# A change to a kernel

A Trainium2 kernel in raw Bass for eight cores. Each change is traced through the code before it is run; then its result is given, and at the end why.

## The inputs

From the reference program:

~~~python
kernel_name = 'mk_decoder_preln_d1_seqx_r4_b8f7da'
~~~

The reference program's inputs, by name, type and shape, before any split over the cores:

~~~text
x: float32 [8, 256, 256]
itok_S_0_31: int32 [256]
ctx_1024: float32 [8, 256, 256]
L0_attn_WQ: float32 [16, 256, 64]
L0_attn_WK: float32 [16, 256, 64]
L0_attn_WV_down: float32 [16, 256, 64]
L0_attn_WV_up: float32 [16, 64, 256]
L0_ffn_gate_w: float32 [1024, 256]
L0_ffn_up_w: float32 [1024, 256]
L0_ffn_down_w: float32 [256, 1024]
L0_ffn_s_in: float32 [1]
L0_ffn_s_in_down: float32 [1]
~~~

## The kernel

This version passes the check below. Parts that the changes do not touch are left out, as marked.

~~~python
from contextlib import ExitStack
import concourse.bass as bass
from concourse import mybir
ALU = mybir.AluOpType
ACT = mybir.ActivationFunctionType
AX = mybir.AxisListType
F32 = mybir.dt.float32
BF16 = mybir.dt.bfloat16
I32 = mybir.dt.int32
P = 128
CORES = 8
FP4_MAX = 6.0
# ... lines 13 to 19 left out
MAGIC, FLOOR = 15 / 16 * 2.0 ** 22, 1.125
ROOT, BASE = 0.43 * 2.0 ** 11, 70 * 2.0 ** 16
# ... lines 22 to 25 left out
def decoder_layer(nc, x, ctx_t, wkq, wv_down, wv_up, gate_w, up_w, down_w, out):
    S, E = out.shape
# ... lines 28 to 30 left out
    I = IC * P
# ... lines 32 to 34 left out
    HALVES = S // P
    NB_X, NB_H, NB_W = E // BLOCK, I // BLOCK, I * E // P // BLOCK
    GCOLS = HD // GROUPS
    HALF_I = I // 2
    CHUNK = I * E // P // 2
    assert (S, E, H, HALVES, EC, IC, PAIRS) == (256, 256, 16, 2, 2, 8, 8)
    with ExitStack() as stack:
        def sb(name, shape, dt=F32):
            return stack.enter_context(nc.sbuf_tensor(name, shape, dt))
        def sem(name):
            return stack.enter_context(nc.semaphore(name))
        wkq_raw = sb("wkq_raw", [P, GROUPS, 2, EC, GCOLS])
        wv_raw = sb("wv_raw", [P, EC, HD])
        wo_sb = sb("wo_sb", [P, PAIRS, E])
        ctx_sb = sb("ctx_sb", [P, L, EC, E])
# ... lines 50 to 56 stand in the diff
        minus_half = sb("minus_half", [P, HALVES])
        layer_sel = sb("layer_sel", [P, HALVES, L])
        sc = sb("sc", [P, 24])
# ... lines 60 to 64 left out
        xnT = sb("xnT", [P, EC, S])
        xs = sb("xs", [P, HALVES, E])
        res = sb("res", [P, HALVES, E])
        ln_stats = sb("ln_stats", [P, 3, HALVES, 6])
# ... lines 69 to 74 stand in the diff
        kq_prod = sb("kq_prod", [P, PAIRS, S])
        row_min = sb("row_min", [P, HALVES, H])
        row_bias = sb("row_bias", [P, HALVES, H])
# ... lines 78 to 82 left out
        xn2 = sb("xn2", [P, HALVES, E])
        xn2T = sb("xn2T", [P, HALVES, EC, P])
        xn3 = xn2
        xqT = sb("xqT", [P, HALVES, EC, P], BF16)
        hid = T0[:].rearrange("p k j s -> p (k j s)").rearrange("p (h i) -> p h i", h=HALVES)
        h_y = wv_raw
        silu_g = T1[:].rearrange("p f j s -> p (f j s)").rearrange("p (h j i) -> p h j i", h=HALVES, j=2)
        vT = sb("vT", [P, PAIRS, S])
        gateT = sb("gateT", [P, EC, I], BF16)
        upT = sb("upT", [P, EC, I], BF16)
        kq_later = kq[:].rearrange("p k n s -> p (k n s)").bitcast(BF16).rearrange("p (u f) -> p u f", u=4)
        h_m, h_q = (kq_later[:, i].rearrange("p (h i) -> p h i", h=HALVES) for i in range(2))
        hqT = kq_later[:, 2].rearrange("p (h c t) -> p h c t", h=HALVES, c=IC)
        downT = kq_later[:, 3].rearrange("p (c o) -> p c o", c=IC)
        SMALL, S8, INV = 5, 4, 3
        w_y = sb("w_y", [P, 2, CHUNK])
        w_m = sb("w_m", [P, 2, CHUNK], BF16)
        w_s = sb("w_s", [P, 3, SMALL, NB_W])
# ... lines 101 to 103 left out
        x_s = sb("x_s", [P, HALVES, SMALL, NB_X])
        h_s = sb("h_s", [P, SMALL, HALVES, NB_H])
        idx_f = sb("idx_f", [P, 3, HALVES])
        bank = [stack.enter_context(nc.psum_tensor(f"bank{i}", [P, 512], F32)) for i in range(8)]
        xnT_ps = bank[6][:].rearrange("p (c s) -> p c s", c=EC)
        qk_ps = [bank[i][:].rearrange("p (n s) -> p n s", n=2) for i in (0, 1)]
        sc_ps = [bank[i] for i in (2, 3, 4, 5)]
# ... lines 111 to 126 left out
        w_in = [sem(f"{n}_in") for n in ("gate", "up", "down")]
        wv_in, wo_in = sem("wv_in"), sem("wo_in")
        ctx_in = [sem(f"ctx_in{i}") for i in range(2)]
        stored = [sem(f"stored{h}") for h in range(HALVES)]
        rows_ready, attn_zero = sem("rows_ready"), sem("attn_zero")
        const_step, ident_done, const_done, rows_step = sem("const_step"), sem("ident_done"), sem("const_done"), sem("rows_step")
# ... lines 133 to 138 stand in the diff
        xnT_full, xnT_ready = sem("xnT_full"), sem("xnT_ready")
        layer_step = sem("layer_step")
        masks_ready = sem("masks_ready")
        qk_full, kq_ready, prod_ready, diag_full = sem("qk_full"), sem("kq_ready"), sem("prod_ready"), sem("diag_full")
# ... lines 143 to 146 left out
        bias_ready = [sem(f"bias{h}_ready") for h in range(HALVES)]
        exp_done = [sem(f"exp{h}_done") for h in range(HALVES)]
        dg_ready = sem("dg_ready")
        dg_shifted = [sem(f"dg{h}_shifted") for h in range(HALVES)]
# ... lines 151 to 153 left out
        attnT_ready = [sem(f"attnT{h}_ready") for h in range(HALVES)]
        v_full, v_copied = sem("v_full"), sem("v_copied")
        spread_full = [sem(f"spread{h}_full") for h in range(HALVES)]
# ... lines 157 to 162 left out
        amax_done, wmax_all = sem("amax_done"), sem("wmax_all")
# ... lines 164 to 169 left out
        h_m_full = [sem(f"h{h}_m_full") for h in range(HALVES)]
        w_m_ready, w_sum, w_rounded, w_clipped, w_done = sem("w_m_ready"), sem("w_sum"), sem("w_rounded"), sem("w_clipped"), sem("w_done")
        wt_full, wt_copied = sem("wt_full"), sem("wt_copied")
        xq_done = [sem(f"xq{h}_done") for h in range(HALVES)]
        xqT_full = [sem(f"xqT{h}_full") for h in range(HALVES)]
        xqT_ready = [sem(f"xqT{h}_ready") for h in range(HALVES)]
        gate_full = [sem(f"gate{h}_full") for h in range(HALVES)]
# ... lines 177 to 185 stand in the diff
        down_full = [sem(f"down{h}_full") for h in range(HALVES)]
        out_ready = [sem(f"out{h}_ready") for h in range(HALVES)]
        (GS_G, GS_U, GS_D, C_G, C_U, C_D, SC_X, R_X, SC_H, R_H,
# ... lines 189 to 191 left out
        def half_blocks(j):
            return slice(j * NB_H // 2, (j + 1) * NB_H // 2)
        def col(c):
            return sc[:, c:c + 1]
        def blocks_of(ap):
            return ap.rearrange("p (n k) -> p n k", k=BLOCK)
        def spread(ap):
            return ap.unsqueeze(2).to_broadcast([P, ap.shape[1], BLOCK])
        def flat(ap):
            return ap.rearrange("p a b -> p (a b)")
        def chunk(n, f):
            return slice(f * CHUNK, (f + 1) * CHUNK)
        def wq4(n, f):
            return ffn_raw[:, n, chunk(n, f)].bitcast(BF16)[:, 0:CHUNK]
        def heads0(u):
            m, j = divmod(u, 2)
            return slice(4 * m + j, 4 * m + 4, 2)
        def heads1(u):
            m, j = divmod(u, 2)
            return slice(8 * m + j, 8 * m + 8, 2)
        def half_rows(h):
            return slice(h * P, (h + 1) * P)
        block = stack.enter_context(nc.Block())
        @block.sync
        def _(sp):
# ... lines 217 to 226 left out
            for h in range(HALVES):
                sp.wait_ge(out_ready[h], 1)
                sp.dma_start(out[half_rows(h)], res[:, h]).then_inc(stored[h], 16)
# ... lines 230 to 232 left out
        def _(pool):
            nc.gpsimd.memset(ident[:], 0.0).then_inc(const_step, 1)
            nc.gpsimd.memset(tri_neg[:], 0.0).then_inc(const_step, 1)
# ... lines 236 to 238 left out
            nc.gpsimd.affine_select(out=ident[:], in_=ident[:], compare_op=ALU.not_equal, fill=1.0, base=0,
                                    pattern=[[-1, P]], channel_multiplier=1).then_inc(ident_done, 1)
            def rstd(i, h):
                pool.wait_ge(ln_vared[i][h], 1)
                nc.gpsimd.tensor_tensor(ln_rstd[:, i, h:h + 1], ln_var[:, i, h:h + 1], minus_half[:, 0:1], ALU.pow).then_inc(ln_ready[i][h], 1)
# ... lines 244 to 248 left out
            def find_layers():
                pool.wait_ge(x_in_done, 16)
                pool_step(nc.gpsimd.tensor_copy(idx_f[:, 0], idx_i))
                pool_step(nc.gpsimd.tensor_scalar(idx_f[:, 1], idx_f[:, 0], 0.0, float(L), ALU.is_lt, ALU.mult))
                pool_step(nc.gpsimd.tensor_tensor(idx_f[:, 2], idx_f[:, 0], idx_f[:, 1], ALU.add))
# ... lines 254 to 257 left out
            def attention_residual():
                pool.wait_ge(xn_ready[0][1], 1)
                nc.gpsimd.tensor_tensor(flat(xs[:]), flat(x_in[:]), flat(xn[:]), ALU.add).then_inc(xs_ready, 1)
            def product(k):
                pool.wait_ge(kq_ready, k + 1)
                nc.gpsimd.tensor_tensor(kq_prod[:, k], kq[:, k, 0], kq[:, k, 1], ALU.mult).then_inc(prod_ready, 1)
            def weight_quotients(w):
                pool.wait_ge(down_inv_ready, 1)
                pool.wait_ge(w_rounded, w - 1)
                n, f = CHUNKS[w]
                nb = slice(f * NB_W // 2, (f + 1) * NB_W // 2)
                nc.gpsimd.tensor_tensor(blocks_of(w_y[:, w % 2]), blocks_of(ffn_raw[:, n, chunk(n, f)]), spread(w_s[:, n, INV, nb]), ALU.mult).then_inc(w_y_ready, 1)
            def weight_round(w):
                pool.wait_ge(w_m_ready, w + 1)
                nc.gpsimd.tensor_tensor(w_y[:, w % 2], w_y[:, w % 2], w_m[:, w % 2], ALU.add).then_inc(w_sum, 1)
                pool.wait_ge(w_sum, w + 1)
                n, f = CHUNKS[w]
                nc.gpsimd.tensor_tensor(wq4(n, f), w_y[:, w % 2], w_m[:, w % 2], ALU.subtract).then_inc(w_rounded, 1)
            def weight_scale(w):
                pool.wait_ge(w_clipped, w + 1)
                n, f = CHUNKS[w]
# ... lines 279 to 302 stand in the diff
            nc.gpsimd.affine_select(out=pair_sel[:, 1:2], in_=pair_sel[:, 1:2], compare_op=ALU.is_ge, fill=1.0, base=D - 1,
                                    pattern=[[0, 1]], channel_multiplier=-1).then_inc(const_done, 1)
            pool.wait_ge(ident_done, 1)
            nc.gpsimd.tensor_copy(ident_b[:], ident[:]).then_inc(const_done, 1)
            rstd(0, 0)
            rstd(0, 1)
            find_layers()
# ... lines 310 to 346 stand in the diff
            def copy_head_rows():
                act.wait_ge(rows_step, PARTS + 1)
                nc.scalar.copy(head_rows[:], rows_f[:].unsqueeze(2).to_broadcast([PARTS * PART_ROWS, H, D])).then_inc(rows_ready, 1)
            def copy_scores0(u):
# ... lines 351 to 353 left out
                nc.scalar.copy(flat(T0[:, u % 4]), sc_ps[u % 4][:]).then_inc(sc_copied[0], 1)
            def exp0(u):
                act.wait_ge(bias_ready[0], u // 2 + 1)
                for i, h in enumerate(range(H)[heads0(u)]):
                    e = nc.scalar.activation(T0[:, u % 4, i], T0[:, u % 4, i], ACT.Exp, bias=row_bias[:, 0, h:h + 1], scale=-EXP_SCALE,
                                             accum_out=row_sum[:, 0, h:h + 1])
                e.then_inc(exp_done[0], 1)
            def copy_scores1(u):
                act.wait_ge(sc_full[1], u + 1)
                nc.scalar.copy(flat(T1[:, u]), sc_ps[u][:]).then_inc(sc_copied[1], 1)
            def exp1(u):
                act.wait_ge(bias_ready[1], u // 2 + 1)
                for i, h in enumerate(range(H)[heads1(u)]):
                    e = nc.scalar.activation(T1[:, u, i], T1[:, u, i], ACT.Exp, bias=row_bias[:, 1, h:h + 1], scale=-EXP_SCALE,
# ... lines 368 to 372 left out
            def diagonal_exp(h):
                act.wait_ge(dg_shifted[h], 1)
                nc.scalar.activation(dg_t[:, h, 2], dg_t[:, h, 1], ACT.Exp, scale=-EXP_SCALE).then_inc(dg_exp[h], 1)
            def copy_attnT(h):
                act.wait_ge(attnT_full[h], 1)
                nc.scalar.copy(attnT[:, h], attnT_ps[0:PARTS * PART_ROWS, 0:P]).then_inc(attnT_ready[h], 1)
            def copy_weights(w):
                act.wait_ge(wt_full, w + 1)
                n, f = CHUNKS[w]
                if n < 2:
                    m = nc.scalar.copy((gateT, upT)[n][:, :, f * HALF_I:(f + 1) * HALF_I], wt_ps.rearrange("p (c o) -> p c o", c=EC))
                else:
                    m = nc.scalar.copy(downT[:, :, f * P:(f + 1) * P], wt_ps.rearrange("p (i o) -> p i o", o=P))
                m.then_inc(wt_copied, 1)
            def weight_magic(w):
                act.wait_ge(w_y_ready, w + 1)
                nc.scalar.activation(w_m[:, w % 2], w_y[:, w % 2], ACT.Abs, scale=MAGIC).then_inc(w_m_full, 1)
            def x_magic(h):
                act.wait_ge(x_y_ready[h], 1)
                nc.scalar.activation(x_m[:, h], x_y[:, h], ACT.Square, scale=ROOT).then_inc(x_m_full[h], 1)
# ... lines 393 to 400 stand in the diff
            def copy_xqT(h):
                act.wait_ge(xqT_full[h], 1)
                nc.scalar.copy(flat(xqT[:, h]), xqT_ps[:, 0:E]).then_inc(xqT_ready[h], 1)
            def silu(h, j):
                act.wait_ge(gate_full[h], j + 1)
                nc.scalar.activation(silu_g[:, h, j], gate_ps[h][j][:], ACT.Silu, scale=col(C_G)).then_inc(silu_ready[h], 1)
            def copy_hqT(h, j):
                act.wait_ge(hqT_full[h], j + 1)
                half = slice(j * IC // 2, (j + 1) * IC // 2)
                nc.scalar.copy(flat(hqT[:, h, half]), hqT_ps[h][j][:, 0:HALF_I]).then_inc(hqT_ready[h], 1)
            def project(k):
                act.wait_ge(qk_full, k + 1)
                nc.scalar.mul(kq[:, k], qk_ps[k % 2], QK_SCALE).then_inc(kq_ready, 1)
            copy_tokens()
            project(0)
            copy_head_rows()
            project(1)
            copy_scores0(0)
            copy_scores0(1)
            project(2)
            project(3)
# ... lines 422 to 488 stand in the diff
                for c in range(EC):
                    m = nc.tensor.matmul(dst, w[:, c], xnT[:, c], start=(c == 0), stop=(c == EC - 1))
                return m
            def project(k):
                g, at = divmod(k * P, GCOLS)
                pe.wait_ge(wkq_in[g], 16)
                if k >= 2:
                    pe.wait_ge(kq_ready, k - 1)
                for n in range(2):
# ... lines 498 to 526 stand in the diff
                pe.wait_ge(prod_ready, k + 1)
                for h in range(HALVES):
                    m = nc.tensor.matmul(diag_ps[:, h, 2 * k:2 * k + 2], kq_prod[:, k, half_rows(h)], pair_sel[:], start=True, stop=True)
                m.then_inc(diag_full, 1)
            def value(f):
                pe.wait_ge(wv_in, 16)
                if f < 2:
                    pe.wait_ge(kq_ready, PAIRS - 1 + f)
                else:
                    pe.wait_ge(v_copied, f - 1)
                for j in range(2):
                    cols = slice((2 * f + j) * P, (2 * f + j + 1) * P)
                    m = weigh(v_ps[f % 2][:, j], wv_raw[:, :, cols])
                m.then_inc(v_full, 1)
            def spread_maxima(n):
                pe.wait_ge(amax_done, n + 1)
                nc.tensor.matmul(wmax_ps[:, n], wmax[:, 0, n:n + 1].to_broadcast([P, P]), ident[:], start=True, stop=True).then_inc(wmax_full, 1)
            def transpose_attention(h, bank7_free=None):
                pe.wait_ge(attn_ready[h], 1)
                if h == 0:
                    pe.wait_ge(wmax_all, 2)
                if bank7_free:
                    pe.wait_ge(*bank7_free)
                nc.tensor.transpose(attnT_ps[0:PARTS * PART_ROWS, 0:P], attn[:, h], ident_b[:]).then_inc(attnT_full[h], 1)
            def spread_attention(h):
                pe.wait_ge(attnT_ready[h], 1)
# ... lines 553 to 572 left out
            def transpose_xn2(h):
                pe.wait_ge(xn_ready[1][h], 1)
# ... lines 575 to 603 left out
            def transpose_x(h, bank7_free):
                pe.wait_ge(xq_done[h], 1)
                pe.wait_ge(*bank7_free)
                for c in range(EC):
                    m = nc.tensor.transpose(xqT_ps[:, c * P:(c + 1) * P], x_q[:, h, c * P:(c + 1) * P], ident_b[:])
                m.then_inc(xqT_full[h], 1)
            def gate_up(h, j):
                pe.wait_ge(xqT_ready[h], 1)
                pe.wait_ge(wt_copied, 3 + j)
                if h == 0:
                    pe.wait_ge(xn_ready[1][1], 1)
# ... lines 615 to 619 left out
                for ps, w, full in ((gate_ps, gateT, gate_full), (up_ps, upT, up_full)):
                    for c in range(EC):
                        m = nc.tensor.matmul(ps[h][j][:], xqT[:, h, c], w[:, c, j * HALF_I:(j + 1) * HALF_I], start=(c == 0), stop=(c == EC - 1))
                    m.then_inc(full[h], 1)
            def transpose_hidden(h, j, bank7_free=None):
                pe.wait_ge(hq_done[h][j], 1)
                if bank7_free:
                    pe.wait_ge(*bank7_free)
                elif h == 1:
                    pe.wait_ge(silu_ready[j], 2 - j)
                else:
                    pe.wait_ge(hid_ready[1], 2)
                for c in range(IC // 2):
                    at = (j * IC // 2 + c) * P
                    m = nc.tensor.transpose(hqT_ps[h][j][:, c * P:(c + 1) * P], h_q[:, h, at:at + P], ident_b[:])
                m.then_inc(hqT_full[h], 1)
            def down(h, j):
                pe.wait_ge(hqT_ready[h], j + 1)
                if j == 0:
                    pe.wait_ge(hid_ready[0], 2)
                    pe.wait_ge(wt_copied, len(CHUNKS))
                for c in range(j * IC // 2, (j + 1) * IC // 2):
                    m = nc.tensor.matmul(down_ps[h], hqT[:, h, c], downT[:, c], start=(c == 0), stop=(c == IC - 1))
                if j == 1:
                    m.then_inc(down_full[h], 1)
# ... lines 645 to 647 left out
            for h in range(HALVES):
                pe.wait_ge(xn_ready[0][h], 1)
# ... lines 650 to 653 left out
            pe.wait_ge(const_done, 4)
            project(0)
# ... lines 656 to 665 stand in the diff
            diagonal(2)
            diagonal(3)
            project(5)
            diagonal(4)
            project(6)
            diagonal(5)
            project(7)
# ... lines 673 to 677 left out
            scores1(0)
            spread_maxima(2)
# ... lines 680 to 693 stand in the diff
            cross(0, 1)
# ... lines 695 to 722 stand in the diff
            def step(ins):
                steps[0] += 1
                ins.then_inc(dve_step, 1)
                dve.wait_ge(dve_step, steps[0])
            def first_moments():
                for h in range(HALVES):
                    nc.vector.bn_stats(ln_stats[:, 0, h], x_in[:, h]).then_inc(ln_stat, 1)
                for h in range(HALVES):
                    dve.wait_ge(ln_stat, h + 1)
                    nc.vector.bn_aggr(ln_mv[:, 0, h], ln_stats[:, 0, h]).then_inc(ln_aggr, 1)
                for h in range(HALVES):
                    dve.wait_ge(ln_aggr, h + 1)
                    nc.vector.tensor_scalar(ln_var[:, 0, h:h + 1], ln_mv[:, 0, h, 1:2], LN_EPS, None, ALU.add).then_inc(ln_vared[0][h], 1)
            def moments(i, h, src):
                step(nc.vector.bn_stats(ln_stats[:, i, h], src))
                step(nc.vector.bn_aggr(ln_mv[:, i, h], ln_stats[:, i, h]))
                nc.vector.tensor_scalar(ln_var[:, i, h:h + 1], ln_mv[:, i, h, 1:2], LN_EPS, None, ALU.add).then_inc(ln_vared[i][h], 1)
# ... lines 740 to 745 stand in the diff
                    dve.wait_ge(sc_copied[half], u + 1)
                    nc.vector.scalar_tensor_tensor(flat(t), flat(t), 0.0, ps[:], ALU.is_equal, ALU.subtract).then_inc(t_ready[half], 1)
# ... lines 748 to 752 left out
                nc.vector.tensor_scalar(row_bias[:, half, n * m:n * m + n], row_min[:, half, n * m:n * m + n], EXP_SCALE, None, ALU.mult).then_inc(bias_ready[half], 1)
            def softmax0(m):
                at = 2 * m % 4
                softmax(0, m, [T0[:, at], T0[:, at + 1]], heads0, sc_ps[at:at + 2])
            def softmax1(m):
                softmax(1, m, [T1[:, 2 * m], T1[:, 2 * m + 1]], heads1, sc_ps[2 * m:2 * m + 2])
            def weight_amax(n):
                dve.wait_ge(w_in[n], 16)
                step(nc.vector.tensor_reduce(w_s[:, n, 0], blocks_of(ffn_raw[:, n]), AX.X, ALU.max, apply_absolute_value=True))
                nc.vector.tensor_reduce(wmax[:, 0, n:n + 1], w_s[:, n, 0], AX.X, ALU.max).then_inc(amax_done, 1)
            def weight_max(n, count):
                dve.wait_ge(wmax_full, n + count)
                nc.vector.tensor_reduce(wmax[:, 1, n:n + count], wmax_ps[:, n:n + count], AX.X, ALU.max).then_inc(wmax_all, 1)
            def weight_scales(n, count):
                dve.wait_ge(wmax_all, (n + count) // 2 + (n + count) % 2)
                cols = lambda c: sc[:, c:c + count]
                step(nc.vector.reciprocal(cols(TMP), wmax[:, 1, n:n + count]))
                step(nc.vector.tensor_scalar(cols(GS_G + n), cols(TMP), FP8_MAX * FP4_MAX, None, ALU.mult))
                nc.vector.tensor_scalar(cols(R_G + n), cols(GS_G + n), NUDGE, None, ALU.mult)
                step(nc.vector.tensor_scalar(cols(SC_G + n), cols(GS_G + n), 1.0 / FP4_MAX, None, ALU.mult))
                block_scales([w_s[:, n:n + count, i] for i in range(SMALL)], range(SC_G + n, SC_G + n + count))
            def scale_down_reciprocals():
                inv = w_s[:, 2, INV]
                nc.vector.tensor_scalar(inv, inv, col(R_D), None, ALU.mult).then_inc(down_inv_ready, 1)
            def input_scales():
                nc.vector.tensor_scalar(col(SC_X), s_in, 1.0 / FP4_MAX, None, ALU.mult)
                nc.vector.tensor_scalar(col(R_X), s_in, NUDGE, None, ALU.mult)
            def output_scales():
                rng = sc[:, C_G:C_D + 1]
                nc.vector.tensor_scalar(sc[:, C_G:C_U + 1], sc[:, GS_G:GS_U + 1], s_in, None, ALU.mult)
                step(nc.vector.tensor_scalar(col(C_D), col(GS_D), s_in_down, None, ALU.mult))
                step(nc.vector.reciprocal(rng, rng))
                step(nc.vector.tensor_scalar(col(TMP), col(C_U), s_in_down, None, ALU.mult))
                nc.vector.tensor_scalar(col(SC_H), col(TMP), 1.0 / FP4_MAX, None, ALU.mult)
                step(nc.vector.tensor_scalar(col(R_H), col(TMP), NUDGE, None, ALU.mult))
            def block_scales(small, scales):
                amax, s, t, inv, s8 = small
                safe, m = s, inv.bitcast(BF16)[:, :, 0:inv.shape[2]]
                for i, scale in enumerate(scales):
                    last = nc.vector.tensor_scalar(s[:, i], amax[:, i], col(scale), FP8_MAX, ALU.mult, ALU.min)
                step(last)
                step(nc.vector.tensor_scalar(m, s, 2.0 ** -6, 2.0 ** 20, ALU.max, ALU.mult))
                step(nc.vector.tensor_tensor(t, s, m, ALU.add))
                nc.vector.scalar_tensor_tensor(safe, t, 2.0 ** 14 + 2.0 ** -9, m, ALU.max, ALU.subtract)
                step(nc.vector.tensor_tensor(s8, t, m, ALU.subtract))
                step(nc.vector.reciprocal(inv, safe))
# ... lines 799 to 802 left out
            def floor(m):
                return nc.vector.tensor_scalar(m, m, FLOOR * MAGIC, None, ALU.max)
            def clip(q):
                return nc.vector.tensor_scalar(q, q, FP4_MAX, -FP4_MAX, ALU.min, ALU.max)
            def weight_quotients(w):
                n, f = CHUNKS[w]
                if w >= 2:
                    dve.wait_ge(w_rounded, w - 1)
                nb = slice(f * NB_W // 2, (f + 1) * NB_W // 2)
                quotients(w_y[:, w % 2], ffn_raw[:, n, chunk(n, f)], R_G + n, w_s[:, n, INV, nb]).then_inc(w_y_ready, 1)
            def weight_floor(w):
                dve.wait_ge(w_m_full, w + 1)
                floor(w_m[:, w % 2]).then_inc(w_m_ready, 1)
            def round_square(q, m, y):
                step(nc.vector.scalar_tensor_tensor(y, m, BASE, y, ALU.add, ALU.subtract))
                return nc.vector.scalar_tensor_tensor(q, m, BASE, y, ALU.add, ALU.subtract)
            def weight_clip(w):
                n, f = CHUNKS[w]
                dve.wait_ge(w_rounded, w + 1)
                clip(wq4(n, f)).then_inc(w_clipped, 1)
# ... lines 823 to 825 left out
            def shift_diagonal(h):
# ... lines 827 to 829 left out
                nc.vector.tensor_tensor(t[:, 1], t[:, 0], row_min[:, h], ALU.subtract).then_inc(dg_shifted[h], 1)
            def attention_weights(h):
# ... lines 832 to 843 left out
                step(nc.vector.tensor_copy(parts[1], t[:, 3]))
                nc.vector.tensor_tensor(parts[2], t[:, 3], parts[1], ALU.subtract).then_inc(attn_ready[h], 1)
            def scale_values(h, q):
                dve.wait_ge(spread_full[h], q + 1)
                v = vT[:, 4 * q:4 * q + 4, half_rows(h)]
                nc.vector.tensor_tensor(v, v, spread_ps[q], ALU.mult).then_inc(v_scaled[h], 1)
            def add_attention(h):
                dve.wait_ge(delta_full[h], 1)
                dve.wait_ge(xs_ready, 1)
                step(nc.vector.scalar_tensor_tensor(res[:, h], delta_ps[h], 1.0 / H, xs[:, h], ALU.mult, ALU.add))
                moments(1, h, res[:, h])
            def select_layers(h, q):
                dve.wait_ge(masks_ready, 1)
                dve.wait_ge(y_full[h], q + 1)
                for i in range(2):
                    l = 2 * q + i
                    add = nc.vector.scalar_tensor_tensor(res[:, h], y_ps[q][:, i], layer_sel[:, h, l:l + 1], res[:, h], ALU.mult, ALU.add)
                    if i == 0:
                        step(add)
                    else:
                        add.then_inc(y_taken[h], 1)
                        dve.wait_ge(y_taken[h], q + 1)
                if q == 3:
                    moments(2, h, res[:, h])
            def x_scales(h):
                dve.wait_ge(xn_ready[2][h], 1)
                small = small_of(x_s[:, h])
                step(nc.vector.tensor_reduce(small[0], blocks_of(xn3[:, h]), AX.X, ALU.max, apply_absolute_value=True))
                block_scales([t.unsqueeze(1) for t in small], [SC_X])
                quotients(x_y[:, h], xn3[:, h], R_X, small[INV]).then_inc(x_y_ready[h], 1)
            def quantise_x(h):
                dve.wait_ge(x_m_full[h], 1)
                q = x_q[:, h]
                step(round_square(q, x_m[:, h], x_y[:, h]))
                step(clip(q))
                nc.vector.tensor_tensor(blocks_of(q), blocks_of(q), spread(x_s[:, h, S8]), ALU.mult).then_inc(xq_done[h], 1)
            def hidden_product(h, j):
                dve.wait_ge(silu_ready[h], j + 1)
                dve.wait_ge(up_full[h], j + 1)
                nc.vector.tensor_tensor(hid[:, h, j * HALF_I:(j + 1) * HALF_I], silu_g[:, h, j], up_ps[h][j][:], ALU.mult).then_inc(hid_ready[h], 1)
# ... lines 884 to 907 stand in the diff
                nc.vector.scalar_tensor_tensor(res[:, h], down_ps[h], col(C_D), res[:, h], ALU.mult, ALU.add).then_inc(out_ready[h], 1)
            dve.wait_ge(x_in_done, 16)
            first_moments()
            for h in range(HALVES):
                normalise(0, h, x_in[:, h], xn[:, h])
# ... lines 913 to 916 left out
            weight_max(0, 2)
            weight_scales(0, 2)
# ... lines 919 to 996 stand in the diff
    import concourse.bacc as bacc
    from concourse.bass_utils import run_bass_kernel_spmd
    x = np.asarray(x)
    B, S, E = x.shape
# ... lines 1001 to 1020 left out
    layers = np.asarray(itok_S_0_31).astype(np.int32).reshape(S // P, P).transpose(1, 0).copy().view(np.float32)
    def by_partition(xb):
        return np.ascontiguousarray(np.concatenate([xb.reshape(S // P, P, E).transpose(1, 0, 2).reshape(P, S // P * E), scales, layers], axis=1))
# ... lines 1024 to 1027 left out
    args.append(nc.dram_tensor("out", (S, E), F32, kind="ExternalOutput").ap())
# ... lines 1029 to 1032 left out
~~~

## The check

Each version is built for the chip and then run in the instruction-level simulator with its race detector on. The run must end, and the outputs must be finite and agree with the reference within bounds. A version can fail by a data race, a semaphore race, a deadlock, NaN or inf, wrong values, a read of memory that it has not written, or a refusal by the build. The simulator fills memory that was never written with NaN and refuses most reads of bytes that still belong to an earlier tile. The race detector takes semaphore waits and drains, with what follows from them, as order. Queue order serves between TensorE's matmuls and transposes, except in the row-tile case below; on another engine it does not order a compute instruction's write after an earlier compute instruction's read, whatever the distance. It also counts as data races, when nothing orders them, two engines on one PSUM bank and 32-partition quadrant, reads included; two matmuls from different row tiles of one tiling mode into one bank and quadrant; and two Pool instructions in which different Q7 cores both read or both write the same 16 partitions, the cores being counted from each operand's start partition. A wait on an engine's compute instruction covers its earlier compute instructions. Most reads of SBUF or PSUM bytes last written under another tensor's name are refused, padding included.

## Change 1, to the kernel above

~~~diff
--- before.py
+++ after.py
@@ -50,7 +50,7 @@
         ffn_raw = sb("ffn_raw", [P, 3, I * E // P])
         ident = sb("ident", [P, P])
         ident_b = sb("ident_b", [P, P], BF16)
-        tri_neg = sb("tri_neg", [P, P], BF16)
+        tri_neg = sb("tri_neg", [P, 2 * P], BF16)
         pair_sel = sb("pair_sel", [P, 2])
         head_rows = sb("head_rows", [PARTS * PART_ROWS, H, D], BF16)
         rows_f = sb("rows_f", [PARTS * PART_ROWS, H])
@@ -69,6 +69,7 @@
         ln_mv = sb("ln_mv", [P, 3, HALVES, 2])
         ln_var = sb("ln_var", [P, 3, HALVES])
         ln_rstd = sb("ln_rstd", [P, 3, HALVES])
+        ln_shift = sb("ln_shift", [P, 3, HALVES])
         kq = sb("kq", [P, PAIRS, 2, S])
         T0 = sb("T0", [P, 4, 2, S])
         T1 = sb("T1", [P, 4, 4, P])
@@ -133,6 +134,7 @@
         ln_stat, ln_aggr = sem("ln_stat"), sem("ln_aggr")
         ln_vared = [[sem(f"ln{i}_vared{h}") for h in range(HALVES)] for i in range(3)]
         ln_ready = [[sem(f"ln{i}_ready{h}") for h in range(HALVES)] for i in range(3)]
+        ln_shifted = [[sem(f"ln{i}_shifted{h}") for h in range(HALVES)] for i in range(3)]
         xn_ready = [[sem(f"xn{i}_ready{h}") for h in range(HALVES)] for i in range(3)]
         dve_step = sem("dve_step")
         xs_ready = sem("xs_ready")
@@ -177,9 +179,6 @@
         up_full = [sem(f"up{h}_full") for h in range(HALVES)]
         silu_ready = [sem(f"silu{h}_ready") for h in range(HALVES)]
         hid_ready = [sem(f"hid{h}_ready") for h in range(HALVES)]
-        h_clipped = [sem(f"h{h}_clipped") for h in range(HALVES)]
-        h_m_ready, h_sum = sem("h_m_ready"), sem("h_sum")
-        h_rounded = [sem(f"h{h}_rounded") for h in range(HALVES)]
         hq_done = [[sem(f"hq{h}_done{j}") for j in range(2)] for h in range(HALVES)]
         hqT_full = [sem(f"hqT{h}_full") for h in range(HALVES)]
         hqT_ready = [sem(f"hqT{h}_ready") for h in range(HALVES)]
@@ -279,24 +278,13 @@
                 q = wq4(n, f)
                 nb = slice(f * NB_W // 2, (f + 1) * NB_W // 2)
                 nc.gpsimd.tensor_tensor(blocks_of(q), blocks_of(q), spread(w_s[:, n, S8, nb]), ALU.mult).then_inc(w_done, 1)
-            def hidden_round(j):
-                cols = slice(j * HALF_I, (j + 1) * HALF_I)
-                y, m = h_y[:, 0, cols], h_m[:, 0, cols]
-                pool.wait_ge(h_m_ready, j + 1)
-                nc.gpsimd.tensor_tensor(y, y, m, ALU.add).then_inc(h_sum, 1)
-                pool.wait_ge(h_sum, j + 1)
-                nc.gpsimd.tensor_tensor(h_q[:, 0, cols], y, m, ALU.subtract).then_inc(h_rounded[0], 1)
-            def hidden_scale(h, j):
-                pool.wait_ge(h_clipped[h], j + 1)
-                q = h_q[:, h, j * HALF_I:(j + 1) * HALF_I]
-                nc.gpsimd.tensor_tensor(blocks_of(q), blocks_of(q), spread(h_s[:, S8, h, half_blocks(j)]), ALU.mult).then_inc(hq_done[h][j], 1)
             nc.gpsimd.memset(rows_f[:], 0.0).then_inc(rows_step, 1)
             for i in range(PARTS):
                 pool.wait_ge(rows_step, i + 1)
                 nc.gpsimd.affine_select(out=rows_f[:], in_=rows_f[:], compare_op=ALU.not_equal, fill=1.0, base=-PART_ROWS * i,
                                         pattern=[[-1, H]], channel_multiplier=1).then_inc(rows_step, 1)
             nc.gpsimd.memset(attn[:], 0.0).then_inc(attn_zero, 1)
-            nc.gpsimd.affine_select(out=tri_neg[:], in_=tri_neg[:], compare_op=ALU.is_ge, fill=-1.0, base=0,
+            nc.gpsimd.affine_select(out=tri_neg[:, 0:P], in_=tri_neg[:, 0:P], compare_op=ALU.is_ge, fill=-1.0, base=0,
                                     pattern=[[1, P]], channel_multiplier=-1).then_inc(const_done, 1)
             nc.gpsimd.affine_select(out=pair_sel[:, 0:1], in_=pair_sel[:, 0:1], compare_op=ALU.is_ge, fill=1.0, base=-D,
                                     pattern=[[0, 1]], channel_multiplier=1).then_inc(const_done, 1)
@@ -310,37 +298,35 @@
             product(0)
             product(1)
             product(2)
+            attention_residual()
             product(3)
-            attention_residual()
             product(4)
+            weight_round(0)
             product(5)
+            weight_round(1)
             product(6)
-            weight_round(0)
             product(7)
             weight_scale(0)
-            weight_round(1)
             weight_round(2)
             weight_scale(1)
+            weight_round(3)
+            weight_scale(2)
+            weight_quotients(4)
+            weight_scale(3)
+            weight_round(4)
+            weight_quotients(5)
+            weight_scale(4)
             rstd(1, 0)
-            weight_scale(2)
-            weight_round(3)
-            weight_quotients(4)
+            weight_round(5)
             rstd(1, 1)
-            weight_quotients(5)
+            weight_scale(5)
             rstd(2, 0)
-            weight_scale(3)
             rstd(2, 1)
-            weight_round(4)
-            weight_round(5)
-            weight_scale(4)
-            weight_scale(5)
-            hidden_round(0)
-            hidden_scale(1, 0)
-            hidden_scale(0, 0)
-            hidden_round(1)
-            hidden_scale(0, 1)
         @block.scalar
         def _(act):
+            def normalise(i, h, dst):
+                act.wait_ge(ln_shifted[i][h], 1)
+                nc.scalar.activation(dst, res[:, h], ACT.Identity, bias=ln_shift[:, i, h:h + 1], scale=ln_rstd[:, i, h:h + 1]).then_inc(xn_ready[i][h], 1)
             def copy_tokens():
                 act.wait_ge(xnT_full, 1)
                 nc.scalar.copy(xnT[:], xnT_ps).then_inc(xnT_ready, 1)
@@ -393,8 +379,7 @@
             def hidden_magic(h, j):
                 act.wait_ge(h_y_ready[h], j + 1)
                 cols = slice(j * HALF_I, (j + 1) * HALF_I)
-                f, scale = ((ACT.Abs, MAGIC), (ACT.Square, ROOT))[h]
-                nc.scalar.activation(h_m[:, h, cols], h_y[:, h, cols], f, scale=scale).then_inc(h_m_full[h], 1)
+                nc.scalar.activation(h_m[:, h, cols], h_y[:, h, cols], ACT.Square, scale=ROOT).then_inc(h_m_full[h], 1)
             def copy_xn2T(h):
                 act.wait_ge(xn2T_full[h], 1)
                 nc.scalar.copy(xn2T[:, h], xn2T_ps[h]).then_inc(xn2T_ready[h], 1)
@@ -422,67 +407,71 @@
             exp0(0)
             copy_scores0(2)
             copy_scores0(3)
+            weight_magic(0)
             project(4)
+            weight_magic(1)
             project(5)
-            weight_magic(0)
+            exp0(1)
             project(6)
-            exp0(1)
+            exp0(2)
             project(7)
-            exp0(2)
             exp0(3)
             copy_scores0(4)
             copy_scores0(5)
-            weight_magic(1)
             copy_scores0(6)
             copy_value(0)
             copy_scores0(7)
+            weight_magic(2)
             exp0(4)
-            weight_magic(2)
             copy_scores1(0)
             copy_scores1(1)
+            weight_magic(3)
             exp0(5)
             copy_value(1)
             exp0(6)
             diagonal_exp(0)
             exp0(7)
             exp1(0)
+            copy_weights(0)
             copy_scores1(2)
             copy_scores1(3)
             exp1(1)
             copy_attnT(0)
             copy_value(2)
             copy_value(3)
+            weight_magic(4)
             exp1(2)
             exp1(3)
             diagonal_exp(1)
-            weight_magic(3)
-            copy_weights(0)
+            copy_weights(1)
             copy_attnT(1)
+            weight_magic(5)
+            normalise(1, 0, xn2[:, 0])
             copy_xn2T(0)
-            copy_weights(1)
-            weight_magic(4)
+            copy_weights(2)
+            normalise(1, 1, xn2[:, 1])
             copy_xn2T(1)
+            copy_weights(3)
+            normalise(2, 0, xn3[:, 0])
             x_magic(0)
-            weight_magic(5)
-            copy_weights(2)
             copy_xqT(0)
             silu(0, 0)
-            copy_weights(3)
+            silu(0, 1)
+            copy_weights(4)
+            normalise(2, 1, xn3[:, 1])
             x_magic(1)
-            silu(0, 1)
+            hidden_magic(0, 0)
+            hidden_magic(0, 1)
+            copy_weights(5)
             copy_xqT(1)
             silu(1, 0)
+            copy_hqT(0, 0)
             silu(1, 1)
-            hidden_magic(0, 0)
+            copy_hqT(0, 1)
             hidden_magic(1, 0)
-            copy_weights(4)
             hidden_magic(1, 1)
-            copy_weights(5)
-            hidden_magic(0, 1)
-            copy_hqT(0, 0)
             copy_hqT(1, 0)
             copy_hqT(1, 1)
-            copy_hqT(0, 1)
         @block.tensor
         def _(pe):
             def weigh(dst, w):
@@ -498,29 +487,31 @@
                     cols = slice(at, at + P)
                     m = weigh(qk_ps[k % 2][:, n], wkq_raw[:, g, n, :, cols])
                 m.then_inc(qk_full, 1)
+            def mask_bank(ps, rhs):
+                nc.tensor.matmul(ps, ident_b[:], rhs, start=True, stop=False)
             def scores0(m):
-                pe.wait_ge(kq_ready, 2 * m + 2)
+                banks = [sc_ps[(2 * m + j) % 4] for j in range(2)]
                 if m >= 2:
                     pe.wait_ge(t_ready[0], 2 * m - 2)
+                for ps in banks:
+                    mask_bank(ps[:], tri_neg[:].unsqueeze(1).to_broadcast([P, 2, S]))
+                pe.wait_ge(kq_ready, 2 * m + 2)
                 for i in range(2):
-                    dst = [sc_ps[(2 * m + j) % 4][:, i * S:(i + 1) * S] for j in range(2)]
                     for j in range(2):
                         rows = slice(D * j, D * j + D)
-                        nc.tensor.matmul(dst[j], kq[rows, 2 * m + i, 0, 0:P], kq[rows, 2 * m + i, 1], start=True, stop=False)
-                    for j in range(2):
-                        t = nc.tensor.matmul(dst[j][:, 0:P], ident_b[:], tri_neg[:], start=False, stop=True)
+                        t = nc.tensor.matmul(banks[j][:, i * S:(i + 1) * S], kq[rows, 2 * m + i, 0, 0:P], kq[rows, 2 * m + i, 1], start=False, stop=(i == 1))
                         if i == 1:
                             t.then_inc(sc_full[0], 1)
             def scores1(m):
                 pe.wait_ge(t_ready[0], 6 + 2 * m)
+                banks = [sc_ps[2 * m + j] for j in range(2)]
+                for ps in banks:
+                    mask_bank(ps[:], tri_neg[:, 0:P].unsqueeze(1).to_broadcast([P, 4, P]))
                 for i in range(4):
                     k = 4 * m + i
-                    dst = [sc_ps[2 * m + j][:, i * P:(i + 1) * P] for j in range(2)]
                     for j in range(2):
                         rows = slice(D * j, D * j + D)
-                        nc.tensor.matmul(dst[j], kq[rows, k, 0, P:S], kq[rows, k, 1, P:S], start=True, stop=False)
-                    for j in range(2):
-                        t = nc.tensor.matmul(dst[j], ident_b[:], tri_neg[:], start=False, stop=True)
+                        t = nc.tensor.matmul(banks[j][:, i * P:(i + 1) * P], kq[rows, k, 0, P:S], kq[rows, k, 1, P:S], start=False, stop=(i == 3))
                         if i == 3:
                             t.then_inc(sc_full[1], 1)
             def diagonal(k):
@@ -656,10 +647,10 @@
             project(1)
             project(2)
             scores0(0)
+            project(3)
             spread_maxima(0)
+            project(4)
             spread_maxima(1)
-            project(3)
-            project(4)
             scores0(1)
             diagonal(0)
             diagonal(1)
@@ -680,14 +671,15 @@
             value(1)
             scores1(1)
             value(2)
-            transpose_attention(0)
             value(3)
+            transpose_weights(0, (wmax_all, 2))
+            transpose_attention(0, (wt_copied, 1))
             spread_attention(0)
-            transpose_weights(0, (attnT_ready[0], 1))
+            transpose_weights(1, (attnT_ready[0], 1))
             project_values(0)
-            transpose_attention(1, (wt_copied, 1))
+            transpose_attention(1, (wt_copied, 2))
             spread_attention(1)
-            transpose_weights(1, (attnT_ready[1], 1))
+            transpose_weights(2, (attnT_ready[1], 1))
             transpose_xn2(0)
             project_values(1)
             cross(0, 0)
@@ -695,28 +687,27 @@
             cross(0, 2)
             transpose_xn2(1)
             cross(0, 3)
+            transpose_weights(3, (wt_copied, 3))
             cross(1, 0)
             cross(1, 1)
             cross(1, 2)
             cross(1, 3)
-            transpose_weights(2, (wt_copied, 2))
-            transpose_x(0, (wt_copied, 3))
-            transpose_weights(3, (xqT_ready[0], 1))
+            transpose_x(0, (wt_copied, 4))
             gate_up(0, 0)
             gate_up(0, 1)
-            transpose_x(1, (wt_copied, 4))
+            transpose_weights(4, (xqT_ready[0], 1))
+            transpose_weights(5, (wt_copied, 5))
+            transpose_x(1, (wt_copied, 6))
             gate_up(1, 0)
             gate_up(1, 1)
-            transpose_weights(4, (xqT_ready[1], 1))
-            transpose_weights(5, (wt_copied, 5))
-            transpose_hidden(0, 0, (wt_copied, 6))
+            transpose_hidden(0, 0, (xqT_ready[1], 1))
+            transpose_hidden(0, 1)
+            down(0, 0)
+            down(0, 1)
             transpose_hidden(1, 0)
-            down(0, 0)
             transpose_hidden(1, 1)
             down(1, 0)
-            transpose_hidden(0, 1)
             down(1, 1)
-            down(0, 1)
         @block.vector
         def _(dve):
             steps = [0]
@@ -740,6 +731,9 @@
             def normalise(i, h, src, dst):
                 dve.wait_ge(ln_ready[i][h], 1)
                 nc.vector.tensor_scalar(dst, src, ln_mv[:, i, h, 0:1], ln_rstd[:, i, h:h + 1], ALU.subtract, ALU.mult).then_inc(xn_ready[i][h], 1)
+            def shift(i, h):
+                dve.wait_ge(ln_ready[i][h], 1)
+                nc.vector.tensor_scalar(ln_shift[:, i, h:h + 1], ln_mv[:, i, h, 0:1], ln_rstd[:, i, h:h + 1], -1.0, ALU.mult, ALU.mult).then_inc(ln_shifted[i][h], 1)
             def softmax(half, m, slots, heads, banks):
                 units = range(2 * m, 2 * m + 2)
                 for u, t, ps in zip(units, slots, banks):
@@ -884,24 +878,17 @@
             def hidden_max(h):
                 dve.wait_ge(hid_ready[h], 2)
                 step(nc.vector.tensor_reduce(h_s[:, 0, h], blocks_of(hid[:, h]), AX.X, ALU.max, apply_absolute_value=True))
-            def hidden_scales():
-                block_scales([flat(h_s[:, i]).unsqueeze(1) for i in range(SMALL)], [SC_H])
+            def hidden_scales(h):
+                block_scales([h_s[:, i, h].unsqueeze(1) for i in range(SMALL)], [SC_H])
             def hidden_quotients(h, j):
                 cols = slice(j * HALF_I, (j + 1) * HALF_I)
                 quotients(h_y[:, h, cols], hid[:, h, cols], R_H, h_s[:, INV, h, half_blocks(j)]).then_inc(h_y_ready[h], 1)
-            def hidden_floor(j):
-                dve.wait_ge(h_m_full[0], j + 1)
-                floor(h_m[:, 0, j * HALF_I:(j + 1) * HALF_I]).then_inc(h_m_ready, 1)
             def hidden_round(h, j):
                 cols = slice(j * HALF_I, (j + 1) * HALF_I)
+                q = h_q[:, h, cols]
                 dve.wait_ge(h_m_full[h], j + 1)
-                round_square(h_q[:, h, cols], h_m[:, h, cols], h_y[:, h, cols]).then_inc(h_rounded[h], 1)
-            def hidden_clip(h, j):
-                dve.wait_ge(h_rounded[h], j + 1)
-                clip(h_q[:, h, j * HALF_I:(j + 1) * HALF_I]).then_inc(h_clipped[h], 1)
-            def hidden_scale(h, j):
-                dve.wait_ge(h_clipped[h], j + 1)
-                q = h_q[:, h, j * HALF_I:(j + 1) * HALF_I]
+                step(round_square(q, h_m[:, h, cols], h_y[:, h, cols]))
+                step(clip(q))
                 nc.vector.tensor_tensor(blocks_of(q), blocks_of(q), spread(h_s[:, S8, h, half_blocks(j)]), ALU.mult).then_inc(hq_done[h][j], 1)
             def add_ffn(h):
                 dve.wait_ge(down_full[h], 1)
@@ -919,78 +906,74 @@
             weight_quotients(0)
             weight_quotients(1)
             weight_floor(0)
+            weight_floor(1)
             softmax0(1)
             weight_amax(2)
             weight_clip(0)
+            weight_clip(1)
             softmax0(2)
             copy_diagonal()
-            weight_floor(1)
             weight_quotients(2)
+            weight_quotients(3)
             softmax0(3)
             shift_diagonal(0)
+            weight_floor(2)
+            weight_floor(3)
+            weight_max(2, 1)
+            weight_scales(2, 1)
+            scale_down_reciprocals()
+            weight_clip(2)
+            weight_clip(3)
             softmax1(0)
-            weight_max(2, 1)
-            weight_floor(2)
             attention_weights(0)
-            weight_quotients(3)
             softmax1(1)
-            weight_clip(1)
+            weight_floor(4)
             scale_values(0, 0)
-            weight_clip(2)
             scale_values(0, 1)
             shift_diagonal(1)
             attention_weights(1)
             add_attention(0)
+            weight_clip(4)
+            weight_floor(5)
+            shift(1, 0)
             scale_values(1, 0)
-            normalise(1, 0, res[:, 0], xn2[:, 0])
             scale_values(1, 1)
-            weight_floor(3)
-            weight_scales(2, 1)
-            scale_down_reciprocals()
+            output_scales()
             select_layers(0, 0)
             add_attention(1)
             select_layers(0, 1)
-            normalise(1, 1, res[:, 1], xn2[:, 1])
-            weight_floor(4)
+            shift(1, 1)
+            weight_clip(5)
             select_layers(0, 2)
-            output_scales()
             select_layers(0, 3)
-            weight_clip(3)
-            normalise(2, 0, res[:, 0], xn3[:, 0])
+            shift(2, 0)
+            select_layers(1, 0)
             x_scales(0)
-            select_layers(1, 0)
+            select_layers(1, 1)
             quantise_x(0)
-            select_layers(1, 1)
-            weight_floor(5)
             select_layers(1, 2)
             select_layers(1, 3)
-            normalise(2, 1, res[:, 1], xn3[:, 1])
+            hidden_product(0, 0)
+            shift(2, 1)
+            hidden_product(0, 1)
             x_scales(1)
-            hidden_product(0, 0)
+            hidden_max(0)
             quantise_x(1)
-            hidden_product(0, 1)
-            hidden_max(0)
-            weight_clip(4)
+            hidden_scales(0)
+            hidden_quotients(0, 0)
+            hidden_quotients(0, 1)
+            hidden_round(0, 0)
+            hidden_round(0, 1)
             hidden_product(1, 0)
             hidden_product(1, 1)
             hidden_max(1)
-            weight_clip(5)
-            hidden_scales()
-            hidden_quotients(0, 0)
+            hidden_scales(1)
             hidden_quotients(1, 0)
-            hidden_floor(0)
             hidden_quotients(1, 1)
             hidden_round(1, 0)
-            hidden_clip(1, 0)
-            hidden_quotients(0, 1)
-            hidden_clip(0, 0)
-            hidden_floor(1)
             hidden_round(1, 1)
-            hidden_clip(1, 1)
-            hidden_scale(1, 1)
-            hidden_clip(0, 1)
+            add_ffn(0)
             add_ffn(1)
-            add_ffn(0)
 def kernel(x, itok_S_0_31, ctx_1024, L0_attn_WQ, L0_attn_WK, L0_attn_WV_down, L0_attn_WV_up,
            L0_ffn_gate_w, L0_ffn_up_w, L0_ffn_down_w, L0_ffn_s_in, L0_ffn_s_in_down):
     import numpy as np
~~~

### Trace

1. The hunks, in order.
   - `tri_neg` widens to `[P, 2 * P]` BF16, and `ln_shift` `[P,3,HALVES]` is new.
   - Semaphores `ln_shifted` are added; `h_clipped`, `h_m_ready`, `h_sum` and `h_rounded` are removed.
   - Pool: `hidden_round` and `hidden_scale` go, `affine_select` covers columns 0:P only, and the order of rounds, scales, quotients and rstd changes.
   - ACT: `normalise` is new (LN 1 and 2), `hidden_magic` always uses Square, and the order changes.
   - PE: a mask matmul now opens each score bank; weight transposes, `transpose_x` and hidden transposes are reordered with new `bank7_free` pairs.
   - DVE: `shift` replaces `normalise(1|2)`, hidden scales become per half, rounding is merged, and the order changes.

2. Mask contents. `memset(tri_neg[:], 0.0)` fills all 256 columns and the select edits 0:128. PE waits `const_done` 4 before `project(0)`; the four increments are tri_neg, two pair_sel and ident_b, all on Pool. That wait covers the earlier memset, so columns 128:256 are zeros written under this name.

3. Does opening with the mask keep the sum? For scores0(0), `start=True` writes all 512 columns of bank 2, then of bank 3, setting every bit. The K=64 products then run with `start=False` into columns 0:256 (i=0) and 256:512 (i=1), and each adds. The Trainium skill's PSUM page says a matmul without first_mm adds where the bit is set. The old code added -1 or 0 after; the new one adds it before, one addition either way. Columns 128:256 of each head get 0. For scores1, four 128-wide copies of the triangle match the four products. `stop` on the last i only changes nothing in hardware per that page.

4. Row tiles: j=0 (rows 0:64) goes to one bank and j=1 (rows 64:128) to the other. The full-height mask is not a second row tile of that mode. Bank reuse: m=2 waits `t_ready[0]` 2 and m=3 waits 4, now ahead of the mask; scores1(0) waits 6 and scores1(1) waits 8. The masks sit behind those waits.

5. ACT normalise. The value is rstd·x + (mean·rstd·−1), which equals (x−mean)·rstd. `shift` takes an SBUF column, a pointer and an immediate; Identity takes pointer scale and bias: legal. `ln_rstd` comes from Pool: DVE waits `ln_ready`, ACT waits `ln_shifted`, so it follows.

6. ACT now reads `res`; can DVE overwrite it first? For (1,0), `select_layers(0,0)` waits `y_full[0]`, whose cross matmul needs xn2T, copied by ACT after its normalise. For (1,1) the same holds through cross(1,0). For (2,h), `add_ffn` waits `down_full`, downstream of `xn_ready[2][h]`. `xn3` is `xn2`: normalise(2,0) overwrites what transpose_xn2(0) read, but ACT waited for `xn2T_full[0]` earlier. These close.

7. `xn_ready[1][1]` is also waited on by gate_up(0,·). It formerly covered DVE through `add_attention(1)` and `select_layers(0,1)`. Now DVE's shift(1,1) stands after both and ACT relays it: same cover. `xn_ready[1][0]` formerly followed `scale_values(1,0)`; now shift(1,0) precedes it. This matters if `xn2T_ps[0]` shares a bank with `spread_ps[0]` and nothing else waits. The bank map (lines 111 to 126) and the tail of `transpose_xn2` are left out. Old cover did not include `scale_values(1,1)` either, which makes a dependence on it less likely. Open, without a printed conflict.

8. Weight pipeline counts. `w_y_ready`: DVE gives 1 to 4, Pool 5 and 6. Pool's quotients(4) waits `down_inv_ready`, a DVE increment after quotients(3), so increments cannot mix. Slots: quotients(2) and (3) wait `w_rounded` 1 and 2; Pool's (4) and (5) wait 3 and 4. magic(2) overwrites w_m[0] only after quotients(2) saw round(0). These are ordered.

9. Early deadlock check. DVE floor(1) needs ACT magic(1), after `project(4)`; PE's project(4) needs `kq_ready` 3, from ACT project(2). clip(1) needs Pool round(1), after product(5), which needs ACT project(5), right after magic(1). PE project(5) follows diagonal(3), needing product(3), before both rounds. PE project(7) follows diagonal(5), needing product(5), after round(0) only. The run proceeds.

10. Middle. DVE floor(3) needs ACT magic(3), after copy_scores1(1): scores1(0) needs `t_ready` 6, given by softmax0(2). clip(3) needs round(3), after weight_scale(1) with `w_clipped` 2. copy_weights(0) on ACT needs PE's transpose after value(3); value(3) needs `v_copied` 2, and copy_value(1) is earlier on ACT. Its `wmax_all` 2 comes from weight_max(2,1), before softmax1(0). DVE floor(4) needs magic(4), which needs attention_weights(0), ahead of it. floor(5) needs magic(5), behind copy_attnT(1); attention_weights(1) precedes it. Then shift(1,0) needs rstd(1,0), behind weight_scale(4), and clip(4) is ahead on DVE. No ring.

11. Bank 7 chain. Weights(0) after `wmax_all` 2; attention(0) after `wt_copied` 1; weights(1) after attnT_ready[0]; attention(1) after 2; weights(2) after attnT_ready[1]; weights(3) after 3; x(0) after 4; weights(4) after xqT_ready[0]; weights(5) after 5; x(1) after 6; hidden(0,0) after xqT_ready[1]. Each predecessor's ACT read is waited for.

12. Late deadlock check. ACT copy_weights(5) sits behind hidden_magic(0,1), which needs DVE quotients(0,1), behind quantise_x(1). That needs x_magic(1) and normalise(2,1), earlier on ACT. shift(2,1) needs hidden_product(0,0), fed by silu(0,0), also earlier; rstd(2,1) needs clip(5), before select_layers(0,2). transpose_x(1) then gets 6. transpose_hidden(0,1) waits `hid_ready[1]` 2: gate_up(1,·) precede it and DVE reaches both products after hidden_round(0,1). copy_hqT(0,0) before silu(1,1) waits only for a transpose after gate_up(1,1). No cycle on the printed lines.

13. Hidden numerics and hazards. `h_s[:, i, h].unsqueeze(1)` is `[P,1,NB_H]`, as block_scales wants; halves are disjoint. The SC_H write is covered by the step on R_H. round_square steps the in-place y, then q, then clip, then the scale incrementing hq_done. Square with ROOT was already used for half 1. `down_ps` halves had interleaved start flags in the passing order, so they occupy separate banks; add_ffn(0) cannot meet down(1). Output_scales follows weight_scales(2,1), so GS_D exists, and ACT's C_G read follows xq_done.

14. Weighing. No certain fault appears. The riskiest new access is ACT's read and rewrite of res and xn2, closed by `act.wait_ge(ln_shifted[i][h], 1)` and the later y_full and xn2T waits. The residue is the unseen bank of xn2T against scale_values(1,0), where a fault would be a bank race. The forecast is a pass.

Verdict before the run: it passes the check (chance of passing: 77 in 100).

### Result

The version passed the check.

## Why change 1 passed

A near version deadlocked:

~~~text
DeadlockException: Deadlock detected!
simulate(): machine quiescent with 21 timeline(s) still parked — deadlock:
  core 0 I-1105: parked on SemWait { wait: SyncWait { sync_type: semaphore, id: 226, ant_name: Some("silu0_ready"), wait_mode: sem_ge_imm, wait_value: Some(1), wait_reg: None }, receive_overhead_ns: 11 }
  core 0 I-1223: parked on SemWait { wait: SyncWait { sync_type: semaphore, id: 96, ant_name: Some("barrier_Pool_Activation_PE_DVE_SP_gather"), wait_mode: sem_ge_imm, wait_value: Some(4), wait_reg: None }, receive_overhead_ns: 8 }
[cut]
~~~

From that version to this one:

~~~diff
--- before.py
+++ after.py
@@ -692,10 +692,10 @@
             cross(1, 1)
             cross(1, 2)
-            transpose_weights(4, (wt_copied, 4))
             cross(1, 3)
-            transpose_x(0, (wt_copied, 5))
+            transpose_x(0, (wt_copied, 4))
             gate_up(0, 0)
             gate_up(0, 1)
-            transpose_weights(5, (xqT_ready[0], 1))
+            transpose_weights(4, (xqT_ready[0], 1))
+            transpose_weights(5, (wt_copied, 5))
             transpose_x(1, (wt_copied, 6))
             gate_up(1, 0)
~~~

The near version broke at the wait in front of `transpose_x(0, ...)` on PE. `wt_copied` counts ACT's `copy_weights` in order. ACT's order is `copy_weights(3)`, `normalise(2, 0, ...)`, `x_magic(0)`, `copy_xqT(0)`, `silu(0, 0)`, `silu(0, 1)`, `copy_weights(4)`. A count of 4 is therefore complete before ACT reaches `copy_xqT(0)`, but a count of 5 is not.

`copy_xqT(0)` waits on `xqT_full[0]`, which only `transpose_x(0, ...)` increments. The rule comes from the code: a wait must not need work queued behind an instruction that itself needs the waiter.

The near version had `transpose_x(0, (wt_copied, 5))`. PE then waited for `copy_weights(4)`, which stood behind `copy_xqT(0)`, which waited for PE. Its message shows I-1105 parked on `silu0_ready` at 1, likely `hidden_product(0, 0)`: `silu(0, 0)` sits behind `copy_xqT(0)` and needs `gate_up(0, 0)`, which sits behind `transpose_x(0, ...)`. The barrier wait of I-1223 is likely a consequence.

Here `transpose_x(0, (wt_copied, 4))` comes first. `transpose_weights(4, (xqT_ready[0], 1))` and `transpose_weights(5, (wt_copied, 5))` follow `gate_up(0, 1)`, so PE has already issued the work that lets ACT go on to `copy_weights(4)`.

On a chip. No chip run of this version is shown, and a pass in the simulator leaves that open.

The trace in hindsight. The forecast was right. Steps 11 and 12 decided it, but incompletely: step 11 only lists "x(0) after 4", and step 12 never tests that count against `copy_xqT(0)` on ACT, the one place the near version broke.

Step 11 is false in "Each predecessor's ACT read is waited for": the first link, `(wmax_all, 2)`, is a count from DVE's `tensor_reduce` in `weight_max`. The other links do come from ACT.

The pass settles step 7's open doubt for the simulator: no race was reported on the bank of `xn2T_ps[0]`. Step 7 rested on the left-out bank map; step 11's chain also rests on the left-out body of `transpose_weights`.

To carry over. When transposes that share a bank are reordered on PE, compare each count waited for on `wt_copied` with ACT's queue: the copy that supplies it must not stand behind a copy that needs the waiting transpose.
